# A change to a kernel

A Trainium2 kernel in raw Bass. Each change is traced through the code before it is run; then its result is given, and at the end why.

## The inputs

From the reference program:

~~~python
kernel_name = 'mk_macaron_d1_jaxref_r8_3621d6'
_drawn_inputs = setup_inputs
def setup_inputs(seed: int=0):
    np.random.seed(seed)
    _w = jnp.asarray
    def _L0_attn_setup():
        import jax, jax.numpy as jnp
        import numpy as np
        B, N, DE, H, DH = (2, 128, 128, 16, 64)
        DK = H * DH
        MIN_EXP = -30.0
        EPS = 0.0001
        key = jax.random.key(seed)
        ks = jax.random.split(key, 8)
        def g(i, shape, sc=1.0):
            return jax.random.normal(ks[i], shape, jnp.float32) * sc
        freqs = 10000.0 ** (-np.arange(DH // 2, dtype=np.float64) / (DH // 2))
        omega = jnp.asarray(np.tile(freqs[None, :], (H, 1)), jnp.float32)
        return {'x': g(0, (B, N, DE)), 'Wq': g(1, (DE, 2 * DK), 1.0 / np.sqrt(DE)), 'Wk': g(2, (DE, 2 * DK), 1.0 / np.sqrt(DE)), 'Wv': g(3, (DE, 2 * DK), 1.0 / np.sqrt(DE)), 'Wo': g(4, (2 * DK, DE), 1.0 / np.sqrt(2 * DK)), 'omega': omega, 'mu_raw': g(5, (H,)) - 2.0, 'sigma_raw': g(6, (H,)), 'eta_raw': jnp.ones((H,), jnp.float32), 'gamma_raw': jnp.ones((H,), jnp.float32), 'tau': jnp.ones((H,), jnp.float32), 'nu_raw': jnp.ones((H,), jnp.float32) * 4.0}
    _L0_attn_in = _L0_attn_setup()
    def _L0_ffn_setup():
        import jax, jax.numpy as jnp
        import numpy as np
        B, S, D = (4, 256, 128)
        E, K = (8, 2)
        H = 176
        key = jax.random.key(seed)
        kx, kr, k1, k2, k3 = jax.random.split(key, 5)
        s = 0.02
        return {'x': jax.random.normal(kx, (B, S, D), dtype=jnp.float32), 'w_router': jax.random.normal(kr, (E, D), dtype=jnp.float32) * s, 'w1': jax.random.normal(k1, (E, D, H), dtype=jnp.float32) * s, 'w2': jax.random.normal(k2, (E, H, D), dtype=jnp.float32) * s, 'w3': jax.random.normal(k3, (E, D, H), dtype=jnp.float32) * s}
    _L0_ffn_in = _L0_ffn_setup()
    _d = {'L0_attn_x': _L0_attn_in['x'], 'L0_attn_Wq': _L0_attn_in['Wq'], 'L0_attn_Wk': _L0_attn_in['Wk'], 'L0_attn_Wv': _L0_attn_in['Wv'], 'L0_attn_Wo': _L0_attn_in['Wo'], 'L0_attn_omega': _L0_attn_in['omega'], 'L0_attn_mu_raw': _L0_attn_in['mu_raw'], 'L0_attn_sigma_raw': _L0_attn_in['sigma_raw'], 'L0_attn_eta_raw': _L0_attn_in['eta_raw'], 'L0_attn_gamma_raw': _L0_attn_in['gamma_raw'], 'L0_attn_tau': _L0_attn_in['tau'], 'L0_attn_nu_raw': _L0_attn_in['nu_raw'], 'L0_ffn_w_router': _L0_ffn_in['w_router'], 'L0_ffn_w1': _L0_ffn_in['w1'], 'L0_ffn_w2': _L0_ffn_in['w2'], 'L0_ffn_w3': _L0_ffn_in['w3']}
    _x0 = _d['L0_attn_x']
    _d['L0_attn_x'] = jax.random.normal(jax.random.fold_in(jax.random.key(seed), 1), (8, 512, 128), dtype=_x0.dtype)
    del _x0
    return _d
def setup_inputs(seed=0):
    import zlib
    import numpy as np
    out = dict(_drawn_inputs(seed))
    spreads = {'L0_attn_eta_raw': (1.0, 0.6),
     'L0_attn_gamma_raw': (1.0, 0.6),
     'L0_attn_tau': (1.0, 0.2),
     'L0_attn_nu_raw': (4.0, 0.6)}
    factors = {'L0_ffn_w_router': 8.0, 'L0_ffn_w1': 8.0, 'L0_ffn_w2': 8.0, 'L0_ffn_w3': 8.0}
    for name, (base, spread) in spreads.items():
        noise = np.random.default_rng([zlib.crc32(name.encode()), seed]).standard_normal(out[name].shape)
        drawn = base * np.exp(spread * noise) if base else spread * noise
        out[name] = jnp.asarray(drawn.astype(out[name].dtype))
    for name, factor in factors.items():
        out[name] = (out[name] * factor).astype(out[name].dtype)
    return out
~~~

## The kernel

This version passes the check below. Parts that the changes do not touch are left out, as marked.

~~~python
from contextlib import ExitStack
import numpy as np
import concourse.bass as bass
from concourse import mybir
F32 = mybir.dt.float32
F32R = mybir.dt.float32r
ALU = mybir.AluOpType
ACT = mybir.ActivationFunctionType
AX = mybir.AxisListType
P = 128
D = 128
B, N = 8, 512
TILES = N // P
TT = B * TILES
H, DH = 16, 64
NE, FH = 8, 176
HC = NE * FH // P
LN_EPS = 1e-5
# ... lines 19 to 22 left out
HIGHEST = 3.0e38
OFF = {0: 0, 2: 128, 3: 512, 1: 1024}
ORDER = (0, 2, 3, 1)
SW = 1280
# ... lines 27 to 37 left out
def mm3(pe, out, lhs, rhs, start, stop):
    pe.matmul(out, lhs[1], rhs[0], start=start, stop=False)
    pe.matmul(out, lhs[0], rhs[1], start=False, stop=False)
    return pe.matmul(out, lhs[0], rhs[0], start=False, stop=stop)
# ... lines 42 to 58 left out
        self.out = out
def dense_phase(nc, s, layer):
    first, last_phase = layer == 0, layer == 1
# ... lines 62 to 81 stand in the diff
            "y_slot", "y_out", "y_turned", "x_done", "stored"))
        var_done, ln_done, root_done, rstd_done, dve = (sem(n) for n in (
            "var_done", "ln_done", "root_done", "rstd_done", "dve"))
        xn_dve, xn_act, xt_done, xhi_done, xlo_done = (sem(n) for n in (
            "xn_dve", "xn_act", "xt_done", "xhi_done", "xlo_done"))
        logit_done, gap_done, exp_done, w_done, wexp_dve, wexp_act, wb_done = (sem(n) for n in (
            "logit_done", "gap_done", "exp_done", "w_done", "wexp_dve", "wexp_act", "wb_done"))
        if first:
# ... lines 90 to 97 left out
            stats = sb("stats", [P, TT, 6])
# ... lines 99 to 105 left out
            head_sem, wr_in, ident_in, w13_in, w2_in, angle_in, cst_in, wvo_in = (sem(n) for n in (
                "head_sem", "wr_in", "ident_in", "w13_in", "w2_in", "angle_in", "cst_in", "wvo_in"))
            sm_e, sm_ln, wr_hi, wr_lo, w13_hi, w13_lo, w2_hi, w2_lo = (sem(n) for n in (
                "sm_e", "sm_ln", "wr_hi", "wr_lo", "w13_hi", "w13_lo", "w2_hi", "w2_lo"))
            wv_t, wv_sb, wp_mm, wp_hi, wp_lo = (sem(n) for n in ("wv_t", "wv_sb", "wp_mm", "wp_hi", "wp_lo"))
            ang_done, turns_done, wrap_done, abs_done, cos_done, sin_done, trig_out = (sem(n) for n in (
                "ang_done", "turns_done", "wrap_done", "abs_done", "cos_done", "sin_done", "trig_out"))
            stats_raw = sem("stats_raw")
# ... lines 114 to 119 stand in the diff
        COPY, TURN, ADD, STATS, AGGR = range(1, 6)
        GROUPS = ((0, 2), (2, 5), (5, 8))
# ... lines 122 to 124 left out
        EXP_AT = (None, 14, 47)
        EXPAND_AT = {b: (b - 1) * HC + 8 for b in range(2, B)}
        SPREAD_AT = {b: (b - 1) * HC + 9 for b in range(1, B)}
        REFINED = {1: 2, 2: 3, 5: 4, 7: 5}
        AGAIN_AT = {0: 51, 1: 53, 2: 62, 3: 76, 4: 82, 5: 84} if first else {}
        VALUE_AT = (24, 34, 56, 67) if first else ()
        PIECES = ((0, 2), (2, 5), (5, HC))
# ... lines 132 to 136 left out
        def scratch(g):
            bank = w_bank[(1, 0, 1)[g]]
            n = (GROUPS[g][1] - GROUPS[g][0]) * TILES
            part = lambda lo: bank[:, lo * GT * NE:lo * GT * NE + n * NE].rearrange("p (t e) -> p t e", e=NE)
            return bank[:, 0:n * 2 * NE].rearrange("p (t a e) -> p t a e", a=2, e=NE), part(2), part(3), part(4)
        def at(table, e):
# ... lines 143 to 148 left out
        def tiles(b0, b1):
            return slice(b0 * TILES, b1 * TILES)
# ... lines 151 to 154 left out
        def _(sp):
# ... lines 156 to 204 left out
        def _(pe):
            def turn_x(j, bank):
                pe.wait_ge(xn_act, j + 1)
                if j < 2:
                    pe.wait_ge(xn_dve, j + 1)
                else:
                    pe.wait_ge(xlo_done, j)
                for q in range(TILES):
                    last = pe.transpose(bank[:, q * P:(q + 1) * P], xn[:, j % 2, q], s.ident[:])
                last.then_inc(xt_done, 1)
            def route(b):
# ... lines 216 to 220 left out
                for q in range(TILES):
                    toks = slice((b * TILES + q) * P, (b * TILES + q + 1) * P)
# ... lines 223 to 226 left out
                last.then_inc(logit_done, 1)
            def spread(b):
                if b == 0:
                    pe.wait_ge(wexp_dve, 1)
# ... lines 231 to 237 stand in the diff
                                        wexp[:, b % 2, q].rearrange("p e j -> p (e j)"), s.ident[:])
                last.then_inc(wb_done, 1)
            def products(e):
                c, k, par = e // HC, e % HC, e % 2
                hid_cols = slice(k * P, (k + 1) * P)
                up_cols = slice((HC + k) * P, (HC + k + 1) * P)
                toks = slice(c * N, (c + 1) * N)
                xT = (s.xT[0][:, toks], s.xT[1][:, toks])
# ... lines 246 to 268 left out
            def value_turn(g):
                pe.wait_ge(wvo_in, 32)
                pe.wait_ge(hid_done, VALUE_AT[g] // HC * HC)
# ... lines 272 to 274 left out
            def value_product(g):
                pe.wait_ge(wv_sb, g + 1)
                for k in range(4):
                    last = pe.matmul(value_bank(g)[:, k * P:(k + 1) * P], wvT[:, k * P:(k + 1) * P], wo_raw[:, g * 4 + k],
                                     start=True, stop=True)
# ... lines 280 to 294 stand in the diff
                if b is not None:
                    wait(pe, x_done, e // HC)
                    turn_x(b, turn_bank(b, e))
                b = at(AGAIN_AT, e)
                if b is not None:
                    wait(pe, x_done, e // HC)
# ... lines 301 to 331 left out
        def _(a):
            def do_silu(e):
                par = e % 2
                a.wait_ge(guw_done, e + 1)
                wait(a, gated_done, e - 1)
                a.activation(silu[:, par], g_bank[par], ACT.Silu).then_inc(silu_done, 1)
# ... lines 338 to 341 left out
            def root(n, b0, b1):
                nc.scalar.preload_act_table_set("natural_log_exp_and_others")
                a.wait_ge(var_done, n + 1)
                a.activation(root_y[:, tiles(b0, b1)], var[:, tiles(b0, b1)], ACT.Ln).then_inc(ln_done, 1)
                a.wait_ge(ln_done, n + 1)
                a.activation(root_y[:, tiles(b0, b1)], root_y[:, tiles(b0, b1)], ACT.Exp,
                             scale=-0.5).then_inc(root_done, 1)
            def normalise(j, q0, q1):
                b = j % B
                if q0 == 0:
                    wait(a, xt_done, j - 1)
                for q in range(q0, q1):
                    t = b * TILES + q
                    last = a.activation(xn[:, j % 2, q], s.x_sb[:, t, :], ACT.Identity,
                                        bias=shift[:, t:t + 1], scale=rstd[:, t:t + 1])
                if q1 == TILES:
                    last.then_inc(xn_act, 1)
            def high(j, bank):
                b = j % B
                a.wait_ge(xt_done, j + 1)
                a.activation(s.xT[0][:, b * N:(b + 1) * N], bank, ACT.Copy).then_inc(xhi_done, 1)
            def exponentials(g):
                n = (GROUPS[g][1] - GROUPS[g][0]) * TILES
                a.wait_ge(gap_done, g + 1)
                a.activation(e_s[:, 0:n], gap[:, 0:n], ACT.Exp).then_inc(exp_done, 1)
# ... lines 367 to 371 left out
            def weights_high(n):
                cols = slice(PIECES[n][0] * P, PIECES[n][1] * P)
                a.activation(s.w13[0][:].rearrange("p (a c) -> p a c", a=2)[:, :, cols], w13_raw[:, :, cols],
                             ACT.Copy).then_inc(w13_hi, 1)
            def down_high(n):
                cols = slice(PIECES2[n][0] * P, PIECES2[n][1] * P)
# ... lines 378 to 390 left out
            if first:
                nc.scalar.preload_act_table_set("natural_log_exp_and_others")
                a.wait_ge(sm_e, 1)
                a.activation(sc[:, 0, 0:H], head_in[:, 0], ACT.Exp, scale=-1.0).then_inc(sm_ln, 1)
                a.activation(sc[:, 2], sc[:, 1], ACT.Exp, scale=-1.0).then_inc(sm_ln, 1)
                a.wait_ge(sm_e, 2)
                a.activation(sc[:, 4], sc[:, 3], ACT.Ln).then_inc(sm_ln, 1)
                a.wait_ge(sm_e, 3)
                a.activation(sc[:, 10, 0:H], sc[:, 8, 3 * H:4 * H], ACT.Ln).then_inc(sm_ln, 1)
# ... lines 400 to 419 stand in the diff
            expand(1)
            for e in range(SLOTS):
                c, k, par = e // HC, e % HC, e % 2
# ... lines 423 to 426 left out
                a.activation(hid_hi[:, par], hid[:, par], ACT.Copy).then_inc(hi_done, 1)
# ... lines 428 to 433 left out
                if b is not None:
                    high(B + b, turn_bank(b, e))
                b = at(EXPAND_AT, e)
                if b is not None:
                    expand(b)
# ... lines 439 to 445 stand in the diff
                    root(4, 3, 6)
# ... lines 447 to 454 stand in the diff
                        normalise(j0 + b, TILES // 2, TILES)
                if first and e == 83:
                    a.wait_ge(s.S["w_in"], 16)
                    a.activation(s.wqk0[0], s.wqk_raw, ACT.Copy).then_inc(s.S["w_hi"], 1)
# ... lines 459 to 486 left out
        def _(g):
            def weights_low(n):
                cols = slice(PIECES[n][0] * P, PIECES[n][1] * P)
# ... lines 490 to 511 left out
        def _(v):
            count = [0]
            def step(ins):
                count[0] += 1
                ins.then_inc(dve, 1)
                v.wait_ge(dve, count[0])
# ... lines 518 to 528 left out
            def variance(b0, b1):
                ts(var[:, tiles(b0, b1)], s.mv[:, tiles(b0, b1), 1], LN_EPS, None, ALU.add).then_inc(var_done, 1)
# ... lines 531 to 542 left out
            def normalise(j, q0, q1):
                b = j % B
                for q in range(q0, q1):
                    t = b * TILES + q
                    last = ts(xn[:, j % 2, q], s.x_sb[:, t, :], s.mv[:, t, 0:1], rstd[:, t:t + 1],
                              ALU.subtract, ALU.mult)
                last.then_inc(xn_dve, 1)
            def low(j, bank):
                b = j % B
                cols = slice(b * N, (b + 1) * N)
                v.wait_ge(xhi_done, j + 1)
                tt(s.xT[1][:, cols], bank, s.xT[0][:, cols].bitcast(F32), ALU.subtract).then_inc(xlo_done, 1)
            wide = lambda x, n: x.unsqueeze(2).broadcast_to([P, n, NE])
            flat = lambda x: x.rearrange("p t e -> p (t e)")
            def size(g):
                return (GROUPS[g][1] - GROUPS[g][0]) * TILES
            def route_gap(g):
                n = size(g)
                both, logits, _, _ = scratch(g)
                v.wait_ge(logit_done, GROUPS[g][1])
                step(v.tensor_copy(second[:, 0:n], both[:, :, 1]))
                step(tt(logits, both[:, :, 0], second[:, 0:n], ALU.add))
                step(v.tensor_reduce(sm[:, 0, 0:n], logits, AX.X, ALU.max))
                tt(gap[:, 0:n], logits, wide(sm[:, 0, 0:n], n), ALU.subtract).then_inc(gap_done, 1)
            def prio(n):
                return s.prio[:].unsqueeze(1).broadcast_to([P, n, NE])
            def prefer(pick, k, n, out):
                step(tt(pick, pick, prio(n), ALU.mult))
                step(v.tensor_reduce(sm[:, k, 0:n], pick, AX.X, ALU.max))
                step(tt(out, pick, wide(sm[:, k, 0:n], n), ALU.is_equal))
            def route_first(g):
                n = size(g)
                _, logits, pick, _ = scratch(g)
                step(tt(pick, logits, wide(sm[:, 0, 0:n], n), ALU.is_equal))
            def route_rest(g):
                n = size(g)
                _, _, pick, rest = scratch(g)
                v.wait_ge(gap_done, g + 1)
                step(stt(rest, pick, -HIGHEST, gap[:, 0:n], ALU.mult, ALU.add))
            def route_second(g):
                n = size(g)
                _, _, _, rest = scratch(g)
                step(v.tensor_reduce(sm[:, 0, 0:n], rest, AX.X, ALU.max))
                step(tt(rest, rest, wide(sm[:, 0, 0:n], n), ALU.is_equal))
            def route_both(g):
                n = size(g)
                _, _, pick, rest = scratch(g)
                step(tt(pick, pick, second[:, 0:n], ALU.add))
            def route_weights(g):
                n = size(g)
                _, _, pick, _ = scratch(g)
                v.wait_ge(exp_done, g + 1)
                step(v.tensor_reduce(sm[:, 1, 0:n], e_s[:, 0:n], AX.X, ALU.add))
                step(v.reciprocal(sm[:, 2, 0:n], sm[:, 1, 0:n]))
                step(tt(pick, pick, wide(sm[:, 2, 0:n], n), ALU.mult))
                tt(w[:, tiles(*GROUPS[g])], pick, e_s[:, 0:n], ALU.mult).then_inc(w_done, 1)
# ... lines 599 to 602 left out
            def weigh(e):
                c, k, par = e // HC, e % HC, e % 2
                if k == 0:
                    v.wait_ge(wb_done, c + 1)
                v.wait_ge(gated_done, e + 1)
                wait(v, lo_done, e - 1)
                tt(hid[:, par], w_bank[c % 2], gated[:, par], ALU.mult).then_inc(hid_done, 1)
# ... lines 610 to 690 left out
            if first:
# ... lines 692 to 697 left out
                aggregate(0, 2)
                variance(0, 2)
# ... lines 700 to 723 stand in the diff
                moments(3)
            for e in range(SLOTS):
                c, k = e // HC, e % HC
                weigh(e)
# ... lines 728 to 737 left out
                for g in (1, 2):
# ... lines 739 to 744 left out
                    if e == ROUTE_AT[g] + 3:
                        route_rest(g)
                        route_second(g)
                    if e == ROUTE_AT[g] + 4:
                        prefer(scratch(g)[3], 2, size(g), second[:, 0:size(g)])
                        route_both(g)
# ... lines 751 to 756 stand in the diff
                    moments(4)
                if e == 1:
                    aggregate(4, 5)
                    variance(2, 5)
# ... lines 761 to 826 left out
def attention_phase(nc, s):
    PAIRS = H * B
    with ExitStack() as ctx:
        sb = lambda name, shape, dt=F32: ctx.enter_context(nc.sbuf_tensor(name, shape, dt))
        sem = lambda name: ctx.enter_context(nc.semaphore(name))
# ... lines 832 to 847 left out
        stats = sb("stats_at", [P, TILES, 6])
        S = s.S
# ... lines 850 to 856 left out
        late_xn = (val_odd[6], val_odd[7])
        scratch = s.p7[:, N - 4 * TILES:N - 2 * TILES], s.p7[:, N - 2 * TILES:N]
# ... lines 859 to 862 left out
        def live(i, r):
            return not isinstance(i, int) or 0 <= i * 16 + r < PAIRS
        def parity(r):
            return (r // B) % 2
# ... lines 867 to 872 stand in the diff
            if isinstance(i, int) and not 0 < i * 2 + r // B + 1 < H:
                return None
            return r // B + 1
        @block.sync
        def _(sp):
# ... lines 878 to 901 left out
        def _(pe):
            def scores(i, r):
                n = i * 16 + r
                wait(pe, S["rot_done"], n + 1)
                wait(pe, S["trc_done"], n - 1)
# ... lines 907 to 910 left out
            def norms(i, r):
                n = i * 16 + r
# ... lines 913 to 918 stand in the diff
                for I in range(TILES):
                    last = pe.matmul(s.p5[:, I:I + 1], squares[:, I * P:(I + 1) * P], s.ones[:, 0:1],
                                     start=True, stop=True)
                last.then_inc(S["q2_done"], 1)
            def project(i, r):
# ... lines 924 to 930 left out
                toks = slice(b * N, (b + 1) * N)
# ... lines 932 to 943 left out
            def values(i, r):
                b = r % B
                if live(i, r + 1):
                    wait(pe, S["qn_done"], i * 16 + r + 2)
                    wait(pe, S["norm_done"], i * 16 + r + 2)
# ... lines 949 to 953 left out
            def turn_x(j):
                pe.wait_ge(S["late_xn"], j + 1)
                wait(pe, S["late_lo"], j)
# ... lines 957 to 962 stand in the diff
                    pe.wait_ge(S["late_lo"], 2)
                wait(pe, S["trc_done"], n + 1)
# ... lines 965 to 968 left out
                for I in range(TILES):
                    for J in range(I + 1):
                        last = pe.matmul(s.p7[:, I * P:(I + 1) * P], turned[:, OFF[I] + J * P:OFF[I] + (J + 1) * P],
# ... lines 972 to 991 stand in the diff
            def build(part, i, off):
                h, par = i * 2 + off, off % 2
                if part == EXP:
                    a.wait_ge(S["w_in"], h * 16 + 16)
                    wait(a, S["qk_done"], (h - 1) * B)
                    a.activation(wqk[par][0][:], wqk_raw[:], ACT.Copy).then_inc(S["w_hi"], 1)
                    a.wait_ge(S["arg_done"], h + 1)
                    a.activation(decay[par][:], decay[par][:], ACT.Exp).then_inc(S["decay_done"], 1)
                elif part == LN:
# ... lines 1001 to 1004 left out
                    a.activation(lam[par][:], decay2[:], ACT.Ln, bias=hp[par][:, A_PLUS_B:A_PLUS_B + 1],
                                 scale=hp[par][:, NEG_A:NEG_A + 1]).then_inc(S["lnv_done"], 1)
# ... lines 1007 to 1014 left out
            def key_norms(i, r):
# ... lines 1016 to 1018 left out
                a.activation(knorm[:], s.p6[:], ACT.Identity,
                             bias=hp[par][:, NEG_NU_A:NEG_NU_A + 1]).then_inc(S["norm_done"], 1)
# ... lines 1021 to 1049 left out
            def late_root():
                a.wait_ge(S["late_var"], 1)
                a.activation(s.late_root, s.late_var, ACT.Ln).then_inc(S["late_ln"], 1)
                a.wait_ge(S["late_ln"], 1)
                a.activation(s.late_root, s.late_root, ACT.Exp, scale=-0.5).then_inc(S["late_root"], 1)
            def late_normalise(j):
                a.wait_ge(S["late_rstd"], 1)
                for q in range(TILES):
                    k = j * TILES + q
                    last = a.activation(late_xn[j][:, q * P:(q + 1) * P], s.x_sb[:, 6 * TILES + k, :], ACT.Identity,
                                        bias=s.late_shift[:, k:k + 1], scale=s.late_rstd[:, k:k + 1])
                last.then_inc(S["late_xn"], 1)
# ... lines 1062 to 1072 stand in the diff
                    late_normalise(0)
                    late_normalise(1)
                if live(i, r):
# ... lines 1076 to 1082 left out
                for part in (EXP, LN):
                    if building(part, i, r):
                        build(part, i, building(part, i, r))
                if live(i, r + 2):
                    square(i, r + 2)
                if live(i, r) and parity(r) == 0:
# ... lines 1089 to 1094 stand in the diff
            def build(i, off):
                h, par = i * 2 + off, off % 2
                g.wait_ge(S["lnv_done"], h + 1)
                apart(g, S["pool_passed"])
                g.tensor_scalar(lam[par][:], lam[par][:], hp[par][:, LAM_SCALE:LAM_SCALE + 1],
                                hp[par][:, NEG_LN_NU:NEG_LN_NU + 1], ALU.mult, ALU.add).then_inc(S["lam0_done"], 1)
            def rotate(i, r):
                n = i * 16 + r
                wait(g, S["cos_done"], n + 1)
                wait(g, S["crossed_in"], 32 * (n + 1))
                wait(g, S["s_done"], n)
                g.tensor_tensor(rot[:], by_cos[:], crossed[:], ALU.add).then_inc(S["rot_done"], 1)
            def spread(i, r):
                n, par = i * 16 + r, parity(r)
                wait(g, S["decay_done"], i * 2 + r // B + 1)
                wait(g, S["norm_done"], n + 1)
                wait(g, S["w_done"], n)
                for I in ORDER:
                    last = g.tensor_tensor(ek[:, span(I)], decay[par][:, span(I)], knorm[:, 0:(I + 1) * P], ALU.mult)
                last.then_inc(S["ek_done"], 1)
# ... lines 1115 to 1124 left out
        def _(v):
# ... lines 1126 to 1160 left out
                v.scalar_tensor_tensor(s.pS[:, 0:SW], s.pS[:, 0:SW], -2.0, ek[:], ALU.mult, ALU.add).then_inc(S["w_done"], 1)
# ... lines 1162 to 1173 left out
            def accumulate(i, r):
                n, b = i * 16 + r, r % B
                v.wait_ge(S["av_done"], n + 1)
                v.wait_ge(S["rinv_done"], n + 1)
                for I in range(TILES):
                    xt = s.x_sb[:, b * TILES + I, :]
                    last = v.scalar_tensor_tensor(xt, s.p7[:, I * P:(I + 1) * P], rinv[:, r % 4, I:I + 1], xt,
                                                  ALU.mult, ALU.add)
                last.then_inc(S["acc_done"], 1)
            def moments(r, n):
                b = r % B
                v.wait_ge(S["acc_done"], n + 1)
                for I in range(TILES):
                    last = v.bn_stats(stats[:, I, :], s.x_sb[:, b * TILES + I, :])
                last.then_inc(S["stat_done"], 1)
                v.wait_ge(S["stat_done"], n + 1 - (H - 1) * B)
                for I in range(TILES):
                    v.bn_aggr(s.mv[:, b * TILES + I, :], stats[:, I, :])
            def turn_parts(i, r):
                n, par = i * 16 + r, parity(r)
                wait(v, S["qk_done"], n + 1)
                wait(v, trig_in[par], (i + r // 16) * 128 + 128)
                wait(v, S["crossed_in"], 32 * n)
                v.tensor_tensor(two(by_sin[:]), two(s.pQK[:]), both(sin[par]), ALU.mult).then_inc(S["bs_done"], 1)
                wait(v, S["rot_done"], n)
                v.tensor_tensor(two(by_cos[:]), two(s.pQK[:]), both(cos[par]), ALU.mult).then_inc(S["cos_done"], 1)
            def late_moments():
                for I in range(TILES):
                    last = v.bn_stats(stats[:, I, :], s.x_sb[:, 7 * TILES + I, :])
                last.then_inc(S["late_stat"], 1)
# ... lines 1204 to 1208 left out
                v.tensor_scalar(s.late_var, s.mv[:, LATE, 1], LN_EPS, None, ALU.add).then_inc(S["late_var"], 1)
            def late_refine():
                t, mean = scratch
                v.wait_ge(S["late_root"], 1)
                v.tensor_copy(t, s.late_root).then_inc(S["late_step"], 1)
                v.wait_ge(S["late_step"], 1)
                v.tensor_tensor(t, t, s.late_root, ALU.mult).then_inc(S["late_step"], 1)
                v.wait_ge(S["late_step"], 2)
                v.tensor_tensor(t, t, s.late_var, ALU.mult).then_inc(S["late_step"], 1)
                v.wait_ge(S["late_step"], 3)
                v.tensor_scalar(t, t, -0.5, 1.5, ALU.mult, ALU.add).then_inc(S["late_step"], 1)
                v.wait_ge(S["late_step"], 4)
                v.tensor_tensor(s.late_rstd, t, s.late_root, ALU.mult).then_inc(S["late_step"], 1)
                v.tensor_scalar(mean, s.mv[:, LATE, 0], -1.0, None, ALU.mult).then_inc(S["late_step"], 1)
                v.wait_ge(S["late_step"], 6)
                v.tensor_tensor(s.late_shift, mean, s.late_rstd, ALU.mult).then_inc(S["late_rstd"], 1)
            def late_low(j):
                cols = slice((6 + j) * N, (7 + j) * N)
# ... lines 1227 to 1242 stand in the diff
                if live(i, r + 2):
                    turn_parts(i, r + 2)
                if live(i, r - 1):
# ... lines 1246 to 1253 left out
                    late_moments()
                if i == 0 and r == 0:
# ... lines 1256 to 1261 stand in the diff
        sb = lambda name, shape, dt=F32: ctx.enter_context(nc.sbuf_tensor(name, shape, dt))
        ps = lambda name, shape: ctx.enter_context(nc.psum_tensor(name, shape, F32))
        s = Shared(args, out)
        s.trig_d = nc.dram_tensor("trig_d", [3, H, DH // 2, N], F32, kind="Internal").ap()
        s.x_sb = sb("x_sb", [P, TT, D])
        s.xT = [sb(f"xT_{h}", [P, B * N], F32R) for h in ("hi", "lo")]
        s.mv = sb("mv", [P, TT, 2])
        s.w13 = [sb(f"w13_{h}", [P, 2 * HC * P], F32R) for h in ("hi", "lo")]
        s.w2s = [sb(f"w2_{h}", [P, HC * P], F32R) for h in ("hi", "lo")]
        s.wr = sb("wr", [P, 2 * NE], F32R)
        s.wp = [sb(f"wp_{h}", [P, H * P], F32R) for h in ("hi", "lo")]
        s.params = sb("params", [P, H, NPAR])
        s.ident = sb("ident", [P, P])
# ... lines 1275 to 1277 left out
        s.prio = sb("prio", [P, NE])
        s.pS = ps("pS", [P, 3 * N])
        s.pQK = ps("pQK", [P, 2 * N])
        s.pV = ps("pV", [P, 2 * N])
        s.p5, s.p6, s.p7 = s.pV[:, 0:N], s.pV[:, N:2 * N], ps("p7", [P, N])
        s.early = sb("early", [P, 3 * HC * P + 16 * N])
        at = [0]
        def part(n):
            at[0] += n
            return s.early[:, at[0] - n:at[0]]
# ... lines 1288 to 1291 left out
        s.late_var, s.late_root, s.late_rstd, s.late_shift = (part(2 * TILES) for _ in range(4))
        at[0] = 3 * HC * P
        s.by_sin, s.by_cos, s.crossed, s.squares, s.rot = (part(2 * N) for _ in range(5))
        s.u, s.z, s.knorm = part(SW), part(SW), part(N)
        names = ("w_in trig_in0 trig_in1 w_hi w_lo hp_done arg_done decay_done decay2_done lnv_done lam0_done "
                 "lam_done qk_done bs_done crossed_in cos_done sq_done rot_done norm_done q2_done qn_done kn_done "
                 "ek_done s_done w_done t_done relu_done ln_done zred_done exp_done v_done "
# ... lines 1299 to 1304 stand in the diff
def kernel(**inputs):
    import concourse.bacc as bacc
# ... lines 1307 to 1341 left out
~~~

## The check

Each version is built for the chip and then run in the instruction-level simulator with its race detector on. The run must end, and the outputs must be finite and agree with the reference within bounds. A version can fail by a data race, a semaphore race, a deadlock, NaN or inf, wrong values, a read of memory that it has not written, or a refusal by the build. The simulator fills memory that was never written with NaN and refuses most reads of bytes that still belong to an earlier tile.

## Change 1, to the kernel above

~~~diff
--- before.py
+++ after.py
@@ -62,20 +62,25 @@
     tag = f"_d{layer}"
     with ExitStack() as ctx:
         sb = lambda name, shape, dt=F32: ctx.enter_context(nc.sbuf_tensor(name + tag, shape, dt))
-        sem = lambda name: ctx.enter_context(nc.semaphore(name + tag))
-        silu = sb("silu", [P, 2, N])
+        sem = lambda name: s.D1[name] if last_phase and name in s.D1 else ctx.enter_context(nc.semaphore(name + tag))
+        silu = s.silu1 if last_phase else sb("silu", [P, 2, N])
         gated = sb("gated", [P, 2, N])
         hid = sb("hid", [P, 2, N])
         hid_hi = sb("hid_hi", [P, 2, N], F32R)
         hid_lo = sb("hid_lo", [P, 2, N], F32R)
         yT = sb("yT", [P, N])
-        wexp = sb("wexp", [P, 2, TILES, NE, P // NE])
-        xn = sb("xn", [P, 2, TILES, P])
-        var, root_y, rstd, shift = (sb(n, [P, TT]) for n in ("var", "root_y", "rstd", "shift"))
         GT = 3 * TILES
-        sm = sb("sm", [P, 4, GT])
-        gap, e_s, second = (sb(n, [P, GT, NE]) for n in ("gap", "e_s", "second"))
-        w = sb("w", [P, TT, NE])
+        if last_phase:
+            wexp, xn, w, sm = s.wexp1, s.xn1, s.w1_, s.sm1
+            var, root_y, rstd, shift = s.var1, s.root1, s.rstd1, s.shift1
+            gap, e_s, second = s.gap1, s.e_s1, s.second1
+        else:
+            wexp = sb("wexp", [P, 2, TILES, NE, P // NE])
+            xn = sb("xn", [P, 2, TILES, P])
+            var, root_y, rstd, shift = (sb(n, [P, TT]) for n in ("var", "root_y", "rstd", "shift"))
+            sm = sb("sm", [P, 4, GT])
+            gap, e_s, second = (sb(n, [P, GT, NE]) for n in ("gap", "e_s", "second"))
+            w = sb("w", [P, TT, NE])
         guw_done, silu_done, gated_done, hid_done, hi_done, lo_done = (sem(n) for n in (
             "guw_done", "silu_done", "gated_done", "hid_done", "hi_done", "lo_done"))
         y_slot, y_out, y_turned, x_done, stored = (sem(n) for n in (
@@ -114,6 +119,8 @@
             x_in = [sem(f"x_in{q}") for q in range(4)]
         g_bank = (s.pS[:, 0:N], s.pQK[:, 0:N])
         u_bank = (s.pS[:, N:2 * N], s.pQK[:, N:2 * N])
+        if last_phase:
+            g_bank, u_bank = g_bank[::-1], u_bank[::-1]
         y_bank = (s.p6[:], s.p7[:])
         w_bank = (s.p5[:], s.pS[:, 2 * N:3 * N])
         SLOTS = B * HC
@@ -231,7 +238,7 @@
                 else:
                     pe.wait_ge(wexp_act, b)
                     wait(pe, hid_done, (b - 1) * HC)
-                if first and b in REFINED:
+                if b in REFINED and (first or b < 3):
                     pe.wait_ge(rstd_done, REFINED[b])
                 for q in range(TILES):
                     last = pe.transpose(w_bank[b % 2][:, q * P:(q + 1) * P],
@@ -280,15 +287,14 @@
                 last.then_inc(wp_mm, 1)
             if first:
                 pe.wait_ge(ident_in, 16)
-            turn_x(0, y_bank[0])
-            turn_x(1, y_bank[1])
-            if first:
+                turn_x(0, y_bank[0])
+                turn_x(1, y_bank[1])
                 pe.wait_ge(wr_lo, 1)
-            route(0)
-            route(1)
-            products(0)
-            products(1)
-            spread(0)
+                route(0)
+                route(1)
+                products(0)
+                products(1)
+                spread(0)
             for e in range(SLOTS):
                 c, k = e // HC, e % HC
                 b = at(TURN_AT, e)
@@ -400,20 +406,16 @@
                 a.wait_ge(wr_in, 32)
                 a.activation(s.wr[:, 0:NE], wr_raw[:], ACT.Copy).then_inc(wr_hi, 1)
                 root(0, 0, 2)
-            else:
-                root(0, 0, B)
-            a.wait_ge(rstd_done, 1)
-            normalise(0, TILES // 2, TILES)
-            normalise(1, TILES // 2, TILES)
-            high(0, y_bank[0])
-            high(1, y_bank[1])
-            if first:
+                a.wait_ge(rstd_done, 1)
+                normalise(0, TILES // 2, TILES)
+                normalise(1, TILES // 2, TILES)
+                high(0, y_bank[0])
+                high(1, y_bank[1])
                 a.wait_ge(w13_in, 32)
                 for n in range(len(PIECES)):
                     weights_high(n)
-            exponentials(0)
-            do_silu(0)
-            if first:
+                exponentials(0)
+                do_silu(0)
                 a.wait_ge(w2_in, 16)
                 for n in range(len(PIECES2)):
                     down_high(n)
@@ -439,7 +441,7 @@
                 if first and e == 2:
                     root(1, 2, 5)
                 if e in EXP_AT:
-                    if first:
+                    if first or e == EXP_AT[1]:
                         root(EXP_AT.index(e) + 1, *((5, B), (0, 3))[EXP_AT.index(e) - 1])
                     exponentials(EXP_AT.index(e))
                 if first and e == 72:
@@ -447,8 +449,7 @@
                 for j0, table in ((0, TURN_AT), (B, AGAIN_AT)):
                     b = at(table, e + 2)
                     if b is not None:
-                        if first:
-                            a.wait_ge(rstd_done, (2 if b < 5 else 3) if j0 == 0 else 4 + b // 3)
+                        a.wait_ge(rstd_done, (2 if b < 5 else 3) if j0 == 0 else 4 + b // 3)
                         normalise(j0 + b, 0, TILES // 2)
                     b = at(table, e + 1)
                     if b is not None:
@@ -700,24 +701,21 @@
                 v.wait_ge(wr_hi, 1)
                 tt(s.wr[:, NE:2 * NE], wr_raw[:], s.wr[:, 0:NE].bitcast(F32), ALU.subtract).then_inc(wr_lo, 1)
                 refine(0, 0, 2, w_bank[0])
-            else:
-                variance(0, B)
-                refine(0, 0, B, w_bank[0])
-            v.wait_ge(rstd_done, 1)
-            normalise(0, 0, TILES // 2)
-            normalise(1, 0, TILES // 2)
-            low(0, y_bank[0])
-            low(1, y_bank[1])
-            route_gap(0)
-            route_first(0)
-            prefer(scratch(0)[2], 1, size(0), scratch(0)[2])
-            route_rest(0)
-            route_second(0)
-            prefer(scratch(0)[3], 2, size(0), second[:, 0:size(0)])
-            route_both(0)
-            route_weights(0)
-            v.wait_ge(w_done, 1)
-            v.tensor_copy(wexp[:, 0], w[:, tiles(0, 1)].unsqueeze(3).broadcast_to([P, TILES, NE, P // NE])).then_inc(wexp_dve, 1)
+                v.wait_ge(rstd_done, 1)
+                normalise(0, 0, TILES // 2)
+                normalise(1, 0, TILES // 2)
+                low(0, y_bank[0])
+                low(1, y_bank[1])
+                route_gap(0)
+                route_first(0)
+                prefer(scratch(0)[2], 1, size(0), scratch(0)[2])
+                route_rest(0)
+                route_second(0)
+                prefer(scratch(0)[3], 2, size(0), second[:, 0:size(0)])
+                route_both(0)
+                route_weights(0)
+                v.wait_ge(w_done, 1)
+                v.tensor_copy(wexp[:, 0], w[:, tiles(0, 1)].unsqueeze(3).broadcast_to([P, TILES, NE, P // NE])).then_inc(wexp_dve, 1)
             gate(0)
             if first:
                 moments(2)
@@ -751,6 +749,12 @@
                     if e == ROUTE_AT[g] + 5:
                         route_weights(g)
                 if not first:
+                    if e == 1:
+                        refine(1, 2, 5, w_bank[1])
+                    if e == 10:
+                        variance(5, B)
+                    if e == 19:
+                        refine(2, 5, B, w_bank[0])
                     continue
                 if e == 0:
                     aggregate(2, 4)
@@ -867,6 +871,13 @@
         def values_made(i, r):
             return i * B + (r // 16) * B + (r % B + 1 if parity(r) == 0 else B)
         FRONT, EXP, LN, LAM, MASK = 1, 2, 3, 4, 5
+        D = s.D1
+        head_x = (s.pQK[:, 0:N], s.pQK[:, N:2 * N])
+        pair = slice(0, 2 * TILES)
+        choice = s.p6.rearrange("p (k t e) -> p k t e", k=8, e=NE)
+        both_logits = s.p6[:, 0:4 * TILES * NE].rearrange("p (t a e) -> p t a e", a=2, e=NE)
+        logits, pick, rest = choice[:, 2], choice[:, 3], choice[:, 4]
+        wide = lambda x: x.unsqueeze(2).broadcast_to([P, 2 * TILES, NE])
         def building(part, i, r):
             if r % B != part:
                 return None
@@ -913,6 +924,8 @@
                 wait(pe, S["sq_done"], n + 1)
                 wait(pe, S["norm_done"], n)
                 wait(pe, S["qn_done"], n)
+                if n == PAIRS - 1:
+                    pe.wait_ge(D["rstd_done"], 1)
                 if live(i, r - 2) and parity(r - 2) == 0:
                     wait(pe, S["val_done"], values_made(i, r - 2))
                 pe.matmul(s.p6[:], s.ones[:], squares[:, N:2 * N], start=True, stop=True).then_inc(S["kn_done"], 1)
@@ -957,6 +970,41 @@
                 for q in range(TILES):
                     last = pe.transpose(s.p7[:, q * P:(q + 1) * P], late_xn[j][:, q * P:(q + 1) * P], s.ident[:])
                 last.then_inc(S["late_xt"], 1)
+            def head_turn(j):
+                pe.wait_ge(D["xn_act"], j + 1)
+                pe.wait_ge(S["sq_done"], PAIRS)
+                pe.wait_ge(S["cos_done"], PAIRS)
+                for q in range(TILES):
+                    last = pe.transpose(head_x[j][:, q * P:(q + 1) * P], s.xn1[:, j, q], s.ident[:])
+                last.then_inc(D["xt_done"], 1)
+            def head_route(b):
+                pe.wait_ge(D["xlo_done"], b + 1)
+                pe.wait_ge(S["norm_done"], PAIRS)
+                for q in range(TILES):
+                    t = b * TILES + q
+                    toks = slice(t * P, (t + 1) * P)
+                    pe.matmul(both_logits[:, t].rearrange("p a e -> p (a e)"), s.xT[0][:, toks], s.wr[:],
+                              start=True, stop=False)
+                    last = pe.matmul(both_logits[:, t, 0], s.xT[1][:, toks], s.wr[:, 0:NE], start=False, stop=True)
+                last.then_inc(D["logit_done"], 1)
+            def head_products(bank):
+                pe.wait_ge(D["xlo_done"], 2)
+                xT = (s.xT[0][:, 0:N], s.xT[1][:, 0:N])
+                for j, cols in enumerate((slice(0, P), slice(HC * P, (HC + 1) * P))):
+                    last = mm3(pe, bank[:, j * N:(j + 1) * N], tuple(h[:, cols] for h in s.w13), xT, True, True)
+                last.then_inc(D["guw_done"], 1)
+            def head_products_next(bank):
+                pe.wait_ge(S["trc_done"], PAIRS)
+                xT = (s.xT[0][:, 0:N], s.xT[1][:, 0:N])
+                for j, cols in enumerate((slice(P, 2 * P), slice((HC + 1) * P, (HC + 2) * P))):
+                    last = mm3(pe, bank[:, j * N:(j + 1) * N], tuple(h[:, cols] for h in s.w13), xT, True, True)
+                last.then_inc(D["guw_done"], 1)
+            def head_spread():
+                pe.wait_ge(D["wexp_dve"], 1)
+                for q in range(TILES):
+                    last = pe.transpose(s.p5[:, q * P:(q + 1) * P],
+                                        s.wexp1[:, 0, q].rearrange("p e j -> p (e j)"), s.ident[:])
+                last.then_inc(D["wb_done"], 1)
             def weigh(i, r):
                 n = i * 16 + r
                 if n == 0:
@@ -972,20 +1020,35 @@
                                          val[:, J * P:(J + 1) * P], start=(J == 0), stop=(J == I))
                 last.then_inc(S["av_done"], 1)
             def a_step(i, r):
+                n = i * 16 + r
                 if live(i, r):
                     scores(i, r)
+                if n == PAIRS - 1:
+                    head_route(0)
+                    head_route(1)
                 if live(i, r + 1):
                     norms(i, r + 1)
                 if live(i, r + 2):
                     project(i, r + 2)
                 if i == 0 and r in (0, 1):
                     turn_x(r)
+                if n == PAIRS - 2:
+                    head_turn(0)
+                if n == PAIRS:
+                    weigh(i, r - 2)
                 if live(i, r - 1):
                     turn(i, r - 1)
+                if n == PAIRS - 2:
+                    head_turn(1)
                 if live(i, r) and parity(r) == 0:
                     values(i, r)
-                if live(i, r - 2):
+                if n == PAIRS:
+                    head_products(s.pQK)
+                elif live(i, r - 2):
                     weigh(i, r - 2)
+                if n == PAIRS + 1:
+                    head_spread()
+                    head_products_next(s.pS)
             steps(nc.tensor, a_step)
         @block.scalar
         def _(a):
@@ -1062,11 +1125,36 @@
             def late_high(j):
                 a.wait_ge(S["late_xt"], j + 1)
                 a.activation(s.xT[0][:, (6 + j) * N:(7 + j) * N], s.p7[:], ACT.Copy).then_inc(S["late_hi"], 1)
+            def head_root(n, b0, b1):
+                at_ = slice(b0 * TILES, b1 * TILES)
+                a.wait_ge(D["var_done"], n + 1)
+                a.activation(s.root1[:, at_], s.var1[:, at_], ACT.Ln).then_inc(D["ln_done"], 1)
+                a.wait_ge(D["ln_done"], n + 1)
+                a.activation(s.root1[:, at_], s.root1[:, at_], ACT.Exp, scale=-0.5).then_inc(D["root_done"], 1)
+            def head_normalise(j):
+                a.wait_ge(D["rstd_done"], 1)
+                for q in range(TILES):
+                    t = j * TILES + q
+                    last = a.activation(s.xn1[:, j, q], s.x_sb[:, t, :], ACT.Identity,
+                                        bias=s.shift1[:, t:t + 1], scale=s.rstd1[:, t:t + 1])
+                last.then_inc(D["xn_act"], 1)
+            def head_high(j):
+                a.wait_ge(D["xt_done"], j + 1)
+                a.activation(s.xT[0][:, j * N:(j + 1) * N], head_x[j], ACT.Copy).then_inc(D["xhi_done"], 1)
             def a_step(i, r):
+                n = i * 16 + r
                 if live(i, r - 1):
                     soften(i, r - 1)
+                if n == PAIRS - 3:
+                    head_root(0, 0, 2)
+                if n == PAIRS:
+                    a.wait_ge(D["gap_done"], 1)
+                    a.activation(s.e_s1[:, pair], s.gap1[:, pair], ACT.Exp).then_inc(D["exp_done"], 1)
+                    head_root(1, 2, 5)
                 if live(i, r + 1):
                     key_norms(i, r + 1)
+                if n == PAIRS - 2:
+                    head_normalise(1)
                 if i == 0 and r == -1:
                     build(LN, 0, 0)
                 if i == 0 and r == 0:
@@ -1089,6 +1177,15 @@
                     values_out(i, r)
                 if i == 0 and r == -1:
                     late_root()
+                if n == PAIRS - 3:
+                    head_normalise(0)
+                if n == PAIRS - 2:
+                    head_high(0)
+                    head_high(1)
+                if n == PAIRS:
+                    nc.scalar.preload_act_table_set("silu_and_others")
+                    a.wait_ge(D["guw_done"], 1)
+                    a.activation(s.silu1[:, 0], s.pQK[:, 0:N], ACT.Silu).then_inc(D["silu_done"], 1)
             steps(nc.scalar, a_step)
         @block.gpsimd
         def _(g):
@@ -1227,16 +1324,77 @@
                 v.wait_ge(S["late_hi"], j + 1)
                 v.tensor_tensor(s.xT[1][:, cols], s.p7[:], s.xT[0][:, cols].bitcast(F32),
                                 ALU.subtract).then_inc(S["late_lo"], 1)
+            def head_variance(b0, b1):
+                at_ = slice(b0 * TILES, b1 * TILES)
+                v.tensor_scalar(s.var1[:, at_], s.mv[:, at_, 1], LN_EPS, None, ALU.add).then_inc(D["var_done"], 1)
+            steps_done = [0]
+            def step(ins):
+                steps_done[0] += 1
+                ins.then_inc(D["head_step"], 1)
+                v.wait_ge(D["head_step"], steps_done[0])
+            def head_refine():
+                t, mean = s.p5[:, N - 4 * TILES:N - 2 * TILES], s.p5[:, N - 2 * TILES:N]
+                v.wait_ge(D["root_done"], 1)
+                step(v.tensor_copy(t, s.root1[:, pair]))
+                step(v.tensor_tensor(t, t, s.root1[:, pair], ALU.mult))
+                step(v.tensor_tensor(t, t, s.var1[:, pair], ALU.mult))
+                step(v.tensor_scalar(t, t, -0.5, 1.5, ALU.mult, ALU.add))
+                step(v.tensor_tensor(s.rstd1[:, pair], t, s.root1[:, pair], ALU.mult))
+                step(v.tensor_scalar(mean, s.mv[:, pair, 0], -1.0, None, ALU.mult))
+                v.tensor_tensor(s.shift1[:, pair], mean, s.rstd1[:, pair], ALU.mult).then_inc(D["rstd_done"], 1)
+            def head_low(j):
+                cols = slice(j * N, (j + 1) * N)
+                v.wait_ge(D["xhi_done"], j + 1)
+                v.tensor_tensor(s.xT[1][:, cols], head_x[j], s.xT[0][:, cols].bitcast(F32),
+                                ALU.subtract).then_inc(D["xlo_done"], 1)
+            prio = s.prio[:].unsqueeze(1).broadcast_to([P, 2 * TILES, NE])
+            top = s.sm1[:, 0:3, pair]
+            def head_gap():
+                v.wait_ge(D["logit_done"], 2)
+                step(v.tensor_copy(s.second1[:, pair], both_logits[:, :, 1]))
+                step(v.tensor_tensor(logits, both_logits[:, :, 0], s.second1[:, pair], ALU.add))
+                step(v.tensor_reduce(top[:, 0], logits, AX.X, ALU.max))
+                v.tensor_tensor(s.gap1[:, pair], logits, wide(top[:, 0]), ALU.subtract).then_inc(D["gap_done"], 1)
+            def head_first():
+                step(v.tensor_tensor(pick, logits, wide(top[:, 0]), ALU.is_equal))
+                step(v.tensor_tensor(pick, pick, prio, ALU.mult))
+                step(v.tensor_reduce(top[:, 1], pick, AX.X, ALU.max))
+                step(v.tensor_tensor(pick, pick, wide(top[:, 1]), ALU.is_equal))
+                v.wait_ge(D["gap_done"], 1)
+                step(v.scalar_tensor_tensor(rest, pick, -HIGHEST, s.gap1[:, pair], ALU.mult, ALU.add))
+            def head_second():
+                step(v.tensor_reduce(top[:, 0], rest, AX.X, ALU.max))
+                step(v.tensor_tensor(rest, rest, wide(top[:, 0]), ALU.is_equal))
+                step(v.tensor_tensor(rest, rest, prio, ALU.mult))
+                step(v.tensor_reduce(top[:, 2], rest, AX.X, ALU.max))
+                step(v.tensor_tensor(s.second1[:, pair], rest, wide(top[:, 2]), ALU.is_equal))
+                step(v.tensor_tensor(pick, pick, s.second1[:, pair], ALU.add))
+            def head_weights():
+                v.wait_ge(D["exp_done"], 1)
+                step(v.tensor_reduce(top[:, 1], s.e_s1[:, pair], AX.X, ALU.add))
+                step(v.reciprocal(top[:, 2], top[:, 1]))
+                step(v.tensor_tensor(pick, pick, wide(top[:, 2]), ALU.mult))
+                v.tensor_tensor(s.w1_[:, pair], pick, s.e_s1[:, pair], ALU.mult).then_inc(D["w_done"], 1)
+                v.wait_ge(D["w_done"], 1)
+                v.wait_ge(S["rot_done"], PAIRS)
+                v.tensor_copy(s.wexp1[:, 0], s.w1_[:, 0:TILES].unsqueeze(3).broadcast_to(
+                    [P, TILES, NE, P // NE])).then_inc(D["wexp_dve"], 1)
             def a_step(i, r):
                 if i == 0 and r == 0:
                     late_refine()
+                n = i * 16 + r
+                if n == PAIRS:
+                    accumulate(i, r - 3)
                 if live(i, r - 1):
                     peaks(i, r - 1)
+                if n == PAIRS - 1:
+                    head_low(0)
+                    head_low(1)
                 if live(i, r):
                     distances(i, r)
                 if live(i, r + 1):
                     query_norms(i, r + 1)
-                if live(i, r - 3):
+                if live(i, r - 3) and n != PAIRS:
                     accumulate(i, r - 3)
                 if isinstance(i, int) and (H - 1) * B <= i * 16 + r - 3 < PAIRS:
                     moments(r - 3, i * 16 + r - 3)
@@ -1256,6 +1414,17 @@
                     build_back(0, 0)
                 if i == 0 and r in (0, 1):
                     late_low(r)
+                if n == PAIRS - 4:
+                    head_variance(0, 2)
+                if n == PAIRS - 3:
+                    head_refine()
+                if n == PAIRS - 1:
+                    head_variance(2, 5)
+                    head_gap()
+                    head_first()
+                if n == PAIRS:
+                    head_second()
+                    head_weights()
             steps(nc.vector, a_step)
 def program(nc, args, out):
     with ExitStack() as ctx:
@@ -1299,6 +1468,20 @@
                  "val_done tr_done trc_done av_done rinv_done acc_done stat_done dve_passed pool_passed sp_passed "
                  "late_stat late_mv late_var late_ln late_root late_rstd late_step late_xn late_xt late_hi late_lo")
         s.S = {n: ctx.enter_context(nc.semaphore(n)) for n in names.split()}
+        names = ("guw_done silu_done var_done ln_done root_done rstd_done xn_act xt_done xhi_done xlo_done "
+                 "logit_done gap_done exp_done w_done wexp_dve wb_done head_step")
+        s.D1 = {n: ctx.enter_context(nc.semaphore(n + "_d1")) for n in names.split()}
+        at[0] = 0
+        s.xn1 = part(2 * N).rearrange("p (j q t) -> p j q t", j=2, q=TILES)
+        at[0] = SW
+        s.var1, s.root1, s.rstd1, s.shift1 = (part(TT) for _ in range(4))
+        s.sm1 = part(4 * 3 * TILES).rearrange("p (k t) -> p k t", k=4)
+        s.gap1, s.e_s1, s.second1 = (part(3 * TILES * NE).rearrange("p (t e) -> p t e", e=NE) for _ in range(3))
+        s.w1_ = part(TT * NE).rearrange("p (t e) -> p t e", e=NE)
+        at[0] = 3 * HC * P + 2 * N
+        s.wexp1 = part(2 * N).rearrange("p (a t e j) -> p a t e j", a=2, t=TILES, e=NE)
+        at[0] = 3 * HC * P + 10 * N
+        s.silu1 = part(2 * N).rearrange("p (a t) -> p a t", a=2)
         dense_phase(nc, s, 0)
         attention_phase(nc, s)
         dense_phase(nc, s, 1)
~~~

### Trace

1. Hunks in order.
 - Dense setup: for layer 1, `sem` takes semaphores from `s.D1`, and silu, wexp, xn, w, sm, var, root, rstd, shift, gap, e_s, second become views of `s.early`.
 - `g_bank`/`u_bank` reversed in layer 1.
 - `spread` waits `rstd_done` for b=1,2 too.
 - The PE, ACT and DVE prologues of layer 1 go.
 - `root` at e=14, the normalise wait, and `refine`/`variance` at e=1, 10, 19 for layer 1.
 - Attention: name `D`, views of pQK and p6; a guard in `norms`; PE, ACT and DVE `head_*` work at n=124..129; `weigh(126)` and `accumulate(125)` moved earlier.
 - Program: 17 semaphores and the views.

2. Counts across the phase border. Head work leaves guw 2, silu 1, var 2, ln 2, root 2, rstd 1, xn_act 2, xt 2, xhi 2, xlo 2, logit 2, gap 1, exp 1, w 1, wexp_dve 1, wb 1. The layer-1 loop then needs `turn_x(2)`: xn_act 3 and xlo 2; group 1: logit 5, gap 2, exp 2; `refine(1)`: root 2; `variance(5,B)` gives var 3, `root(2,5,B)` at e=14 waits 3. `xn_dve` is waited only for j<2, which no longer runs in layer 1. Every number fits.

3. Bank parity. `head_products(s.pQK)` puts gate and up for e=0 in pQK halves 0 and 1; reversed `g_bank[0]` is `pQK[:,0:N]` and `u_bank[0]` is `pQK[:,N:2N]`. `head_products_next(s.pS)` covers e=1 with weight columns P:2P and (HC+1)P:(HC+2)P, matching `products(1)`. Right.

4. Could p5 be shared unsafely by `head_refine`? DVE writes p5 columns 496..511 at step 125, after `query_norms(126)` on its own queue. The next PE write to p5 is `norms(127)` at PE step 126, behind `pe.wait_ge(D["rstd_done"], 1)`, posted by the last refine instruction. `values` runs only at parity 0; steps 120..127 have parity 1. No bank overlap.

5. Does that guard make a cycle? DVE 124 posts var 1; ACT 125 does `head_root`; DVE 125 refines; ACT 125 normalises j=0; PE 126 passes `norms(127)` and then `head_turn(0)`. ACT 126 handles `key_norms(127)` before `head_normalise(1)`; PE 126 does `head_turn(1)` after `turn(125)`; ACT then does both highs. DVE 127 does the lows, PE 127 routes, DVE 127 takes `logit_done` 2, ACT 128 takes gap 1, DVE 128 takes exp 1. Each wait looks to an earlier point.

6. pQK reuse. `head_turn` waits `sq_done` 128 and `cos_done` 128. `turn_parts` issues the by_sin product ahead of the by_cos one on strict FIFO DVE, and the squares are the other reader. `head_products` waits `xlo_done` 2, and `head_low` follows `head_high`. The xT columns of batches 0 and 1 were last projected at steps 118 and 119. Safe.

7. p6: `head_route` waits `norm_done` 128, so the knorm read is over. both_logits is 8x2x8=128 columns; choice[2..4] is columns 128..319. Two matmuls per tile, the first with start; the start for the next tile clears bits only after the earlier group has closed, which the Trainium skill's PSUM page allows. The DVE operations take one PSUM tensor input each, the other being SBUF, as that page demands.

8. Moved weigh. At PE step 128 `weigh(126)` runs before `turn(127)`. It waits trc 127, from `turn(126)` at step 127. p7 must be free of `accumulate(125)`, which DVE now does first in step 128; that needs av 126 from `weigh(125)` at PE 127 and rinv 126, whose producer is left out but which had to be ready at the old place in this step. `elif` avoids a double call. Step 129 runs `weigh(127)`, then spread and the next products after trc 128.

9. Overlays. wexp1 starts at 4224+1024, exactly by_cos, guarded by `S["rot_done"], PAIRS`. silu1 starts at 4224+5120, which is u, with 1024 of 1280 columns; ACT writes it after guw 1, a product issued after `turn(127)`, and matmuls complete in order. xn1 (0..1023) and var1..w1_ (1280..1999, 128+48+288+256=720) lie over parts whose lines are left out. They cannot be settled; the builds of the last heads are over by step 124, since `building` returns None for head 16.

10. `mv` into `head_variance`. `moments(1)` runs at DVE step 124 (n-3=121), `moments(4)` at step 127. `v.bn_aggr` there carries no increment, and `head_variance` reads `mv` in the same step. Is that read ordered? The Trainium skill's VectorE page says DVE order alone does not make a read-after-write safe, though one intervening DVE operation removed the stale read. At 124 `turn_parts(126)` lies between, but its waits concern older work. The `live(i, r - 1)` block also lies between; its lines are left out. It may hold a DVE self-wait, such as the reduction behind `zred_done`; that would order both reads, but is unproven. This remains the open place.

11. Other same-engine chains. `head_refine`, `head_gap`, `head_first`, `head_second` and `head_weights` use `step`, each count waited before the next dependent read; `gap_done` and `w_done` are waited explicitly. ACT `head_root` waits `ln_done`. `head_normalise` reads x_sb after `rstd_done`, which follows the accumulates and their moments.

12. Layer-1 loop. `refine(1,2,5,w_bank[1])` at e=1 precedes `spread(1)` at e=9, guarded by rstd 2. `refine(2,5,B,w_bank[0])` at e=19 uses p5 before `spread(2)` at e=20, guarded by rstd 3. ACT's normalise now waits rstd. DVE self-waits through `gated_done` cover its own later uses. The time of the b=5 turn is left out, yet group 2's exponentials are at e=47, so it appears to lie well after 19.

13. `D = s.D1` hides the module's 128 inside attention; no printed attention line uses `D` as a number. Semaphores rise by 17.

14. Weighing: counts, banks and step order all close. The riskiest access is `head_variance` reading `mv` just after `bn_aggr`, closed only if the omitted r-1 block self-waits; the early overlays come next. No failure is certain on the printed lines, so a pass is forecast with real doubt toward a race.

Verdict before the run: it passes the check (chance of passing: 62 in 100).

### Result

The version failed with a data race.

~~~text
RaceCondition: Single-core race (core 0)
READ(mv) without proper synchronization with prior op WRITE(mv) which is DVE instruction #2816, but this READ is only synchronized with DVE instructions through #2815.
Prior Instruction I-20344 : DVE BNStatsAggregate wait:S[stat_done]>=2 out=[dt.float32@mv_set+8:[[64, 128], [1, 2]]] in=[dt.float32@stats_at_set:[[24, 128], [1, 6]]] 
Current Instruction I-20356 : DVE TensorScalarPtr out=[dt.float32@early_set+1280:[[12416, 128], [1, 8]]] in=[dt.float32@mv_set+1:[[64, 128], [2, 8]], 0.00001] op0=AluOpType.add reverse0=False op1=AluOpType.bypass reverse1=False apply_transpose=False is_tensor_scalar_addr=False is_scalar_tensor_tensor=False is_tensor_tensor_scan=False negate_second_output=False  update:S[var_done_d1]++1
~~~

## Trying a fix

Step 10 found this fault: the first `bn_aggr` of `moments(1)`, DVE #2816 writing `mv` offset 8, is unordered before `head_variance(0, 2)`, ordered only through #2815. The aggregates need their own completion count; `head_variance(2, 5)` after `moments(4)` needs the same cure.

~~~diff
--- before.py
+++ after.py
@@ -1286,5 +1286,6 @@
                 v.wait_ge(S["stat_done"], n + 1 - (H - 1) * B)
                 for I in range(TILES):
-                    v.bn_aggr(s.mv[:, b * TILES + I, :], stats[:, I, :])
+                    last = v.bn_aggr(s.mv[:, b * TILES + I, :], stats[:, I, :])
+                last.then_inc(D["head_mv"], 1)
             def turn_parts(i, r):
                 n, par = i * 16 + r, parity(r)
@@ -1326,4 +1327,5 @@
                                 ALU.subtract).then_inc(S["late_lo"], 1)
             def head_variance(b0, b1):
+                v.wait_ge(D["head_mv"], b1)
                 at_ = slice(b0 * TILES, b1 * TILES)
                 v.tensor_scalar(s.var1[:, at_], s.mv[:, at_, 1], LN_EPS, None, ALU.add).then_inc(D["var_done"], 1)
@@ -1470,5 +1472,5 @@
         s.S = {n: ctx.enter_context(nc.semaphore(n)) for n in names.split()}
         names = ("guw_done silu_done var_done ln_done root_done rstd_done xn_act xt_done xhi_done xlo_done "
-                 "logit_done gap_done exp_done w_done wexp_dve wb_done head_step")
+                 "logit_done gap_done exp_done w_done wexp_dve wb_done head_step head_mv")
         s.D1 = {n: ctx.enter_context(nc.semaphore(n + "_d1")) for n in names.split()}
         at[0] = 0
~~~

`moments` runs once per batch, so `head_mv` is 2 after batch 1 and 5 after batch 4, exactly the `b1` of the two calls. Both waits follow their increments on DVE, and later increments follow the waits, so no cycle or semaphore race arises. One semaphore is added. The early overlays and the layer-1 refinements ran nowhere yet; a second fault hidden there is the main risk. Chance of passing: 64 in 100.

The patched version passed the check.

The pass confirms that the aggregates' missing completion was the fault, and that no other fault shows to the check; the patched version was not run on a chip. The patch cures it with a real completion count and keeps the whole change. It gives up only the overlap of `head_variance` with the last aggregates, at one more semaphore. The guard before the second `head_variance` was not tested alone, so its need is not proven.

## Why change 1 failed

The rule comes from the message and the VectorE page of the Trainium skill: DVE queue order alone does not order a read after a write. Before the change, layer 1 called `variance(0, B)` in the next phase, outside the attention block; that separation likely protected `mv`.

Chip harm is unclear. The page measured stale reads between consecutive DVE operations, and one intervening operation removed them. In the first case `turn_parts(126)` puts two between.

The trace in hindsight. Step 10 named the exact pair and noted that the aggregate "carries no increment". It then let a guessed self-wait, "such as the reduction behind `zred_done`", keep a pass alive, and step 14 forecast it. The printed evidence leaned the other way: no printed wait between `moments` and `head_variance` is shown to depend on the new aggregates. The intervening-operation measurement bears on the chip and gives the checker no completion edge.

The semaphore name `late_mv` beside `late_stat` also hinted that this pattern gets its own increment.

Step 10 rightly treated the read at 127 as the same hazard; the patched version guards it with `head_mv` at 5. Step 9 left the early overlays unsettled; the passing run raised no complaint there.

To carry over. When a read is moved from a later phase into the DVE step that writes its data, find an increment on the last writer, or on a later compute instruction of its queue, and a wait before the read that covers it, or an explicit drain between the two. Without either, count the pair as a race, even with other DVE operations between.
